# A change to a kernel

A Trainium2 kernel in raw Bass. Each change is traced through the code before it is run; then its result is given, and at the end why.

## The inputs

From the reference program:

~~~python
kernel_name = 'mk_seq_postln_d1_jaxref_r4_fa6ba5'
~~~

The reference program's inputs, by name, type and shape:

~~~text
L0_attn_x: float32 [8, 512, 512]
L0_attn_wq: float32 [512, 2048]
L0_attn_wk: float32 [512, 512]
L0_attn_wv: float32 [512, 512]
L0_attn_wo: float32 [2048, 512]
L0_ffn_gate_w: float32 [8, 512]
L0_ffn_W: float32 [512, 512]
L0_ffn_atoms: float32 [64, 4096]
L0_ffn_expert_atom_weights: float32 [8, 64]
L0_ffn_importance: float32 [8, 4096]
L0_ffn_mask_idx: int32 [4096]
~~~

## The kernel

This version passes the check below. Parts that the changes do not touch are left out, as marked.

~~~python
from contextlib import ExitStack
import concourse.bass as bass
from concourse import mybir
F32 = mybir.dt.float32
F32R = mybir.dt.float32r
BF16 = mybir.dt.bfloat16
I32 = mybir.dt.int32
U32 = mybir.dt.uint32
ALU = mybir.AluOpType
ACT = mybir.ActivationFunctionType
AX = mybir.AxisListType
P = 128
NB, T, DM = 8, 512, 512
H, HKV, HD = 16, 4, 128
G = H // HKV
C = DM // P
TT = T // P
NIT = NB * HKV
NE, NA, NS = 8, 64, 4096
NJ = NS // P
QUAD = 4
NT = NB * TT
# ... lines 23 to 25 left out
CAP = NB * T
ETILES = CAP // P
TILES = (2 * CAP + NE * (P - 1)) // P
GROUP = 4
TURNS = -(-TILES // GROUP)
JT = GROUP * TURNS
# ... lines 32 to 42 left out
class Routing:
    def __init__(self, sb, sem, psum, r_dram, x1_dram, table):
        self.psum, self.r_dram, self.x1_dram, self.table = psum, r_dram, x1_dram, table
        self.product8 = sb("route_product8", [P, 2, NE])
        self.stats = sb("route_stats", [P, 6])
# ... lines 48 to 55 left out
        self.gap = sb("route_gap", [P, 2])
        self.number = sb("route_number", [P, NE])
# ... lines 58 to 62 left out
        self.rank_i = sb("route_rank_i", [P, 2], I32)
        self.tile_i = sb("route_tile_i", [P, 2], I32)
        self.place_i = sb("route_place_i", [P, 2], I32)
# ... lines 66 to 77 stand in the diff
        self.s_var = sem("route_var")
        self.s_rstd_ready = sem("route_rstd_ready")
        self.s_x1_ready = sem("route_x1_ready")
        self.s_x1_out = sem("route_x1_out")
        self.s_gap_ready = sem("route_gap_ready")
        self.s_gap_exp = sem("route_gap_exp")
# ... lines 84 to 87 left out
        self.s_placed = sem("route_placed")
        self.s_token_copied = sem("route_token_copied")
# ... lines 90 to 93 left out
class First:
    def __init__(self, sb, sem):
# ... lines 96 to 102 left out
        self.s_w_in = [sem(f"weight_slot_{j}_loaded") for j in range(1 + G)]
# ... lines 104 to 107 left out
        self.s_xt, self.s_xt_hi, self.s_xt_lo = sem("xT_ready"), sem("xT_hi_ready"), sem("xT_lo_ready")
def build(nc, x, wq, wk, wv, wo, gate_w, w_ffn, atoms, eaw, importance, mask_idx, out):
    r_dram = nc.dram_tensor("attn_residual", (NT - TT, P, DM), F32, kind="Internal").ap()
# ... lines 111 to 117 stand in the diff
    wq_v = wq.rearrange("(c p) n -> p c n", p=P)
    wk_v = wk.rearrange("(c p) n -> p c n", p=P)
    wv_v = wv.rearrange("(c p) n -> p c n", p=P)
    wo_v = wo.rearrange("(h p) n -> p h n", p=P)
    with ExitStack() as top:
        def sem(name):
            return top.enter_context(nc.semaphore(name))
        ident = top.enter_context(nc.sbuf_tensor("ident", [P, P], F32))
# ... lines 126 to 128 left out
        psum = top.enter_context(nc.psum_tensor("psum", [P, 8, 512], F32))
# ... lines 130 to 133 left out
        s_passed = sem("waits_passed")
        def sb(name, shape, dt=F32):
            return top.enter_context(nc.sbuf_tensor(name, shape, dt))
        R = Routing(sb, sem, psum, r_dram, x1_dram, table)
        y_acc = top.enter_context(nc.sbuf_tensor("y_acc", [P, TT, DM], F32))
        with ExitStack() as early:
            def early_sb(name, shape, dt=F32):
                return early.enter_context(nc.sbuf_tensor(name, shape, dt))
            F = First(early_sb, sem)
            R.place_early(early_sb)
            expert_entries(nc, sem, psum, ident, ident_bf, causal_bf, lower, upper, ones, R, F, row_i, entry_sum, d_dram,
                           x_rows, wq_v, wk_v, wv_v, gate_w, w_ffn, atoms, eaw, importance, mask_idx)
            attention(nc, sem, s_passed, psum, ident, ident_bf, causal_bf, upper, ones, R, F, row_i, entry_sum, y_acc, x_rows,
                      r_store, d_dram, wq_v, wk_v, wo_v)
        experts(nc, sem, s_passed, psum, ident, upper, ones, R, y_acc, gate_w, d_dram, y_dram)
        combine(nc, sem, s_passed, R, y_dram, out_rows)
def route_load(sp, R, tt, row):
    wait_apart(sp, R.s_x1_out, 16 * (tt + 1), R.passed)
    wait_apart(sp, R.s_ranks_read, tt + 1, R.passed)
    sp.dma_start(R.rows[:], row).then_inc(R.s_rows_in, 16)
def route_store(sp, R, tt, row):
    wait_apart(sp, R.s_x1_ready, tt + 1, R.passed)
    sp.dma_start(row, R.rows[:]).then_inc(R.s_x1_out, 16)
def route_rstd(pool, R, tt):
    wait_apart(pool, R.s_var, tt + 1, R.passed)
# ... lines 159 to 170 stand in the diff
def route_ranks(pe, R, tt, upper, ones, bank):
    pe.wait_ge(R.s_chosen_ready, tt + 1)
    pe.wait_ge(R.s_ranks_read, tt + 1)
# ... lines 174 to 176 left out
def route_step(dve, R, tt, k, ins):
    ins.then_inc(R.s_chain, 1)
    wait_apart(dve, R.s_chain, tt * CHAIN + k, R.passed)
def route_variance(dve, R, tt):
# ... lines 181 to 183 left out
    dve.tensor_scalar(R.var_eps[:], R.mean_var[:, 1:2], EPS, None, ALU.add).then_inc(R.s_var, 1)
def route_normalize(dve, R, tt):
    dve.wait_ge(R.s_rstd_ready, tt + 1)
    dve.tensor_scalar(R.rows[:], R.rows[:], R.mean_var[:, 0:1], R.rstd[:], ALU.subtract, ALU.mult).then_inc(R.s_x1_ready, 1)
    dve.wait_ge(R.s_x1_ready, tt + 1)
def route_logits(dve, R, tt, experts):
    for e in experts:
        dve.tensor_tensor_reduce(R.product[:, e % 2], R.rows[:], R.gate[:, e], 1.0, 0.0, ALU.mult, ALU.add,
                                 R.logits[:, e:e + 1]).then_inc(R.s_chain, 1)
        if e:
            wait_apart(dve, R.s_chain, tt * CHAIN + 2 + e, R.passed)
def route_choose(dve, R, tt):
    step = lambda k, ins: route_step(dve, R, tt, k, ins)
    wait_apart(dve, R.s_chain, tt * CHAIN + 10, R.passed)
    step(11, dve.tensor_scalar(R.clipped[:], R.logits[:], 50.0, -50.0, ALU.min, ALU.max))
    step(12, dve.max(R.best[:], R.clipped[:]))
    dve.tensor_tensor(R.gap[:, 0:1], R.best[:, 1:2], R.best[:, 0:1], ALU.subtract).then_inc(R.s_gap_ready, 1)
    step(13, dve.max_index(R.best_at[:], R.best[:], R.clipped[:]))
    step(14, dve.tensor_copy(R.expert[:], R.best_at[:, 0:2]))
    for k in range(2):
        last = dve.tensor_scalar(R.chosen[:, k], R.number[:], R.expert[:, k:k + 1], None, ALU.is_equal)
    step(15, last)
    dve.tensor_tensor(R.chosen[:, 2], R.chosen[:, 0], R.chosen[:, 1], ALU.add).then_inc(R.s_chosen_ready, 1)
    dve.tensor_copy(R.experts[:, :, bass.ds(tt, 1)].rearrange("p k a -> p (k a)"), R.expert[:])
# ... lines 208 to 215 stand in the diff
    dve.tensor_copy(R.ranks[:], R.psum[:, bank, 0:NE]).then_inc(R.s_ranks_read, 1)
    wait_apart(dve, R.s_ranks_read, tt + 2, R.passed)
    step(18, dve.tensor_tensor(R.counts[:], R.counts[:], R.chosen[:, 2], ALU.add))
    for k in range(2):
        step(19 + k, dve.tensor_tensor_reduce(R.product8[:, k], R.ranks[:], R.chosen[:, k], 1.0, 0.0, ALU.mult, ALU.add,
# ... lines 221 to 227 left out
    dve.wait_ge(R.s_placed, 32 * (tt + 1))
    dve.tensor_tensor(R.place_tile[:], R.tile_f[:], R.place_i[:], ALU.add).then_inc(R.s_place_ready, 1)
# ... lines 230 to 232 left out
def split_slot(pool, F, j, k, passed):
    pool_round(pool, F.w_hi[:, j], F.w_raw[:, j]).then_inc(F.s_pool_step, 1)
    wait_apart(pool, F.s_pool_step, k + 1, passed)
    pool.tensor_tensor(F.w_lo[:, j], F.w_raw[:, j], F.w_hi[:, j].bitcast(F32), ALU.subtract).then_inc(F.s_w_split, 1)
def high_xT(act, F, psum, b, chunks):
    for c in chunks:
        act.wait_ge(F.s_xt, b * C + c + 1)
        act.copy(F.xT_hi[:, c], psum[:, (BANK_A, BANK_C)[c % 2], :]).then_inc(F.s_xt_hi, 1)
# ... lines 241 to 253 left out
def expert_entries(nc, sem, psum, ident, ident_bf, causal_bf, lower, upper, ones, R, F, row_i, entry_sum, d_dram, x_rows,
                   wq_v, wk_v, wv_v, gate_w, w_ffn, atoms, eaw, importance, mask_idx):
    with ExitStack() as ctx:
        def sb(name, shape, dt=F32):
            return ctx.enter_context(nc.sbuf_tensor(name, shape, dt))
        idx_i, idx_r_i, idx_c_i = sb("idx_i", [P, NJ], I32), sb("idx_r_i", [P, NJ], I32), sb("idx_c_i", [P, NJ], I32)
        idx_f, row_f, dup, gap_f = sb("idx_f", [P, NJ]), sb("row_f", [P, NJ]), sb("dup", [P, NJ]), sb("gap_f", [P, NJ])
# ... lines 261 to 267 stand in the diff
        atoms_sb, imp_sb = sb("atoms_sb", [NA, NS]), sb("imp_sb", [NE, NS])
        w_sb, wT = sb("w_sb", [P, TT, DM]), sb("wT", [P, C, DM])
        fill_sb = sb("fill_sb", [P, 2, DM * NE])
        s_const_step, s_const = sem("consts_step"), sem("consts_ready")
# ... lines 272 to 277 left out
        s_wT_pe, s_wT = sem("w_ffn_turned"), sem("w_ffnT_ready")
# ... lines 279 to 299 left out
        def _(pool):
            pool.dma_start(idx_i[:], mask_idx.rearrange("(p j) -> p j", p=P)).then_inc(s_idx_in, 16)
            pool.dma_start(eaw_sb[:], eaw).then_inc(s_eaw_in, 16)
            pool.dma_start(R.gate[:].rearrange("p e d -> p (e d)"),
                           gate_w.rearrange("e d -> (e d)").unsqueeze(0).broadcast_to([P, NE * DM])).then_inc(s_gate_in, 16)
            pool.memset(ident[:], 0.0).then_inc(s_const_step, 1)
# ... lines 306 to 313 left out
            pool.affine_select(out=ident[:], in_=ident[:], compare_op=ALU.not_equal, fill=1.0, base=0,
                               pattern=[[-1, P]], channel_multiplier=1).then_inc(s_const, 1)
            pool.affine_select(out=causal_bf[:], in_=causal_bf[:], compare_op=ALU.is_ge, fill=MASKED, base=0,
                               pattern=[[-1, P]], channel_multiplier=1).then_inc(s_const, 1)
            pool.affine_select(out=lower[:], in_=lower[:], compare_op=ALU.is_gt, fill=0.0, base=0,
                               pattern=[[-1, P]], channel_multiplier=1).then_inc(s_const, 1)
# ... lines 320 to 323 left out
            pool.iota(spare_i[:], pattern=[[0, 1]], base=DM * DM, channel_multiplier=1).then_inc(s_const, 1)
            pool.wait_ge(s_const, 4)
            pool.tensor_copy(ident_bf[:], ident[:]).then_inc(s_const, 1)
            pool.tensor_copy(R.number[:], number_i[:])
            halves = R.table.rearrange("(h p n) a -> h p (n a)", h=2, p=P // 2)
            for half in range(2):
                pool.dma_start(halves[half], zeros_i[0:P // 2]).then_inc(R.s_placed, 16)
            for c in range(C):
                pool.wait_ge(s_wT, c + 1)
                if c >= 2:
                    pool.wait_ge(s_fill_out[c % 2], 16)
                pool_round(pool, fill_sb[:, c % 2].rearrange("p (r e) -> p r e", e=NE),
                                 wT[:, c, :].unsqueeze(2).broadcast_to([P, DM, NE])).then_inc(s_fill, 1)
# ... lines 337 to 340 left out
            pool.wait_ge(R.s_placed, 32)
        @block.tensor
        def _(pe):
            pe.wait_ge(s_const, 5)
# ... lines 345 to 350 left out
            pe.transpose(psum[0:NA, 5, 64:64 + NE], eaw_e[:], ident[0:NE, 0:NE]).then_inc(s_mixT_pe, 1)
# ... lines 352 to 365 left out
            pe.wait_ge(s_wT, C)
# ... lines 367 to 384 left out
        def _(act):
# ... lines 386 to 388 left out
            act.activation(entry[:].rearrange("p j e -> p (j e)"), psum[:, 4, 0:NJ * NE], ACT.Exp,
                           scale=-1.0).then_inc(s_imp_e, 1)
            high_xT(act, F, psum, 0, range(C))
            act.wait_ge(F.s_wv_in, 16)
            act.copy(F.wv_hi[:], F.wo_raw[:, 0:C, :]).then_inc(F.s_wv_hi, 1)
        @block.vector
        def _(dve):
            chain = 0
            def after(ins):
                nonlocal chain
                chain += 1
                ins.then_inc(s_chain, 1)
                dve.wait_ge(s_chain, chain)
# ... lines 402 to 408 left out
            dve.tensor_scalar(idx_r_i[:], idx_i[:], SHIFT, None, ALU.logical_shift_right)
            after(dve.tensor_scalar(idx_c_i[:], idx_i[:], DM - 1, SHIFT, ALU.bitwise_and, ALU.logical_shift_left))
            dve.wait_ge(s_exp, 1)
# ... lines 412 to 420 stand in the diff
            after(dve.tensor_copy(spare_f[:], spare_i[:]))
            dve.tensor_scalar(gap_f[:], row_f[:], -1.0, spare_f[:, 0:1], ALU.mult, ALU.add).then_inc(s_gap, 1)
            flat = entry[:].rearrange("p j e -> p (j e)")
            dve.wait_ge(s_imp_e, 1)
            after(dve.tensor_scalar(flat, flat, 1.0, None, ALU.add))
            after(dve.reciprocal(flat, flat))
            low_xT(dve, F, psum, 0, range(C))
            dve.wait_ge(s_mixed, 1)
            dve.tensor_tensor(flat, psum[:, 6, 0:NJ * NE], flat, ALU.mult).then_inc(s_entry, 1)
# ... lines 430 to 432 left out
            for q in range(NJ // QUAD):
# ... lines 434 to 442 left out
                dve.tensor_tensor(same_lower[:, q % 2], same[:, q % 2], lower[:].unsqueeze(1).broadcast_to([P, QUAD, P]),
                                  ALU.mult).then_inc(s_same_lower, 1)
# ... lines 445 to 454 left out
def wait_apart(eng, semaphore, count, passed):
    eng.wait_ge(semaphore, count)
    eng.sem_inc(passed, 1)
# ... lines 458 to 470 left out
def attention(nc, sem, s_passed, psum, ident, ident_bf, causal_bf, upper, ones, R, F, row_i, entry_sum, y_acc, x_rows, r_store,
              d_dram, wq_v, wk_v, wo_v):
    with ExitStack() as ctx:
        def sb(name, shape, dt=F32):
            return ctx.enter_context(nc.sbuf_tensor(name, shape, dt))
# ... lines 476 to 490 left out
        row_now = sb("row_now", [P, 1], I32)
        entry_now = sb("entry_now", [P, NE])
        s_wo_in = [sem(f"wo_head_{h}_loaded") for h in range(G)]
# ... lines 494 to 498 left out
        s_norm = sem("probs_normalized")
# ... lines 500 to 508 left out
        s_y, s_y_acc = sem("y_tiles_ready"), sem("y_tiles_added")
# ... lines 510 to 512 left out
        def _(sp):
# ... lines 514 to 525 left out
            def iteration(b, g, it, kind, route):
                if route:
                    wait_apart(sp, s_r_out, 16 * b, s_passed)
# ... lines 529 to 542 left out
                if kind == "batch":
                    wait_apart(sp, s_y_acc, TT + (it + 1) * TT, s_passed)
                    sp.dma_start(r_store[bass.ds(b, 1)].rearrange("a p t d -> (a p) t d"), y_acc[:]).then_inc(s_r_out, 16)
                    wait_apart(sp, s_seed, b + 2, s_passed)
                    wait_apart(sp, s_xt, (b + 2) * C, s_passed)
                    sp.dma_start(x_in[:], x_rows[bass.ds(next_batch(b), 1)].rearrange("a p t d -> (a p) t d")).then_inc(s_x_in, 16)
# ... lines 549 to 553 left out
            sp.wait_ge(R.s_x1_out, 16 * (NT - TT + 1))
        @block.gpsimd
        def _(pool):
            def split_v(g, k):
                src = v_raw[:, :, bass.ds(g * HD, HD)]
                pool.tensor_copy(v_hi[:], src).then_inc(s_pool_step, 1)
                wait_apart(pool, s_pool_step, k + 1, s_passed)
                pool.tensor_tensor(v_lo[:], src, v_hi[:].bitcast(F32), ALU.subtract).then_inc(s_vg, 1)
            def split_wo(h, it, k):
                wait_apart(pool, s_wo_in[h], 16 * (it + 1), s_passed)
                pool_round(pool, wo_hi[:, h], wo_raw[:, h]).then_inc(s_pool_step, 1)
                wait_apart(pool, s_pool_step, k + 1, s_passed)
                pool.tensor_tensor(wo_lo[:, h], wo_raw[:, h], wo_hi[:, h].bitcast(F32), ALU.subtract).then_inc(s_wo, 1)
            def normalize(n, buf):
                wait_apart(pool, s_inv, n + 1, s_passed)
# ... lines 569 to 572 left out
                last.then_inc(s_norm, 1)
            def slot(it_next, j, k):
                wait_apart(pool, s_w_in[j], 16 * (it_next + 1), s_passed)
                if j == 0:
                    wait_apart(pool, s_k, it_next, s_passed)
                else:
                    wait_apart(pool, s_q, (it_next - 1) * G + j, s_passed)
# ... lines 580 to 586 left out
            STEPS = 1 + G + 1 + G
# ... lines 588 to 782 left out
        def _(act):
# ... lines 784 to 795 left out
            def pT(n, units):
                for u in units:
                    a, z = UNIT[u]
                    act.wait_ge(s_pt, 3 * n + u + 1)
                    act.copy(pT_hi[:, a:z], psum[:, BANKS_PT[u], 0:z - a]).then_inc(s_pt_hi, 1)
# ... lines 801 to 808 left out
            def kT(it):
                act.wait_ge(s_k, it + 1)
                act.copy(kT_hi[:], psum[:, BANK_A, :]).then_inc(s_k_hi, 1)
            def oT(n, h):
                act.wait_ge(s_o, n + 1)
                act.copy(oT_hi[:, h], psum[:, BANK_B, :]).then_inc(s_o_hi, 1)
            def v(b):
                for t in range(TT):
                    act.wait_ge(s_v, b * TT + t + 1)
                    act.copy(v_raw[:, t], psum[:, (BANK_C, BANK_B)[t % 2], :]).then_inc(s_v_raw, 1)
# ... lines 819 to 856 left out
        def _(dve):
# ... lines 858 to 865 left out
            def inverse(n, buf):
                dve.wait_ge(s_exp, 3 * n + 3)
                dve.reciprocal(row_inv[:, buf], row_sum[:, buf]).then_inc(s_inv, 1)
# ... lines 869 to 883 left out
            def qT(n, buf):
                dve.wait_ge(s_q_hi, n + 1)
                dve.scalar_tensor_tensor(out=qT_lo[:, buf], in0=psum[:, BANK_A, :], scalar=SCALE,
                                         in1=qT_hi[:, buf].bitcast(F32), op0=ALU.mult, op1=ALU.subtract).then_inc(s_q_lo, 1)
# ... lines 888 to 893 left out
            def add_rows(it, t):
                dve.wait_ge(s_y, it * TT + t + 1)
                dve.tensor_tensor(y_acc[:, t], psum[:, (BANK_C, BANK_B)[t % 2], :], y_acc[:, t], ALU.add).then_inc(s_y_acc, 1)
# ... lines 897 to 951 left out
def experts(nc, sem, s_passed, psum, ident, upper, ones, R, rows, gate_w, d_dram, y_dram):
    LAST = NT - TT
    with ExitStack() as ctx:
        def sb(name, shape, dt=F32):
            return ctx.enter_context(nc.sbuf_tensor(name, shape, dt))
        d_hi, d_lo = sb("d_hi", [P, C, NE, DM], F32R), sb("d_lo", [P, C, NE, DM], F32R)
        STAGES = 3
# ... lines 959 to 965 stand in the diff
        tile_expert, tile_start, tile_step = sb("tile_expert", [P, JT]), sb("tile_start", [P, JT]), sb("tile_step", [P, JT])
        tile_expert_i, tile_number_i = sb("tile_expert_i", [P, JT], I32), sb("tile_number_i", [P, JT], I32)
        behind, behind_tiles = sb("behind", [P, NE, JT]), sb("behind_tiles", [P, NE, JT])
        row, row_step = sb("row", [P, 2 * NT]), sb("row_step", [P, 2 * NT])
        gate_rows, gateT = sb("gate_rows", [NE, DM]), sb("gateT", [P, C, NE])
        x1T, logitsT = sb("x1T", [P, C, TT * P]), sb("logitsT", [NE, TT * P])
        stats, mean_var, var_eps = sb("last_stats", [P, TT, 6]), sb("last_mean_var", [P, TT, 2]), sb("last_var_eps", [P, TT])
        rstd, halves = sb("last_rstd", [P, TT]), sb("minus_halves", [P, TT])
        clipped, best = sb("last_clipped", [P, TT, NE]), sb("last_best", [P, TT, 8])
        best_at, gap, share_sum = sb("last_best_at", [P, TT, 8], U32), sb("last_gap", [P, 2, TT]), sb("last_share_sum", [P, TT])
        expert, chosen = sb("last_expert", [P, TT, 2]), sb("last_chosen", [P, 3, TT, NE])
        before = sb("chosen_before", [P, TT + 1, NE])
        ranks, rank, product8 = sb("last_ranks", [P, TT, NE]), sb("last_rank", [P, TT, 2]), sb("last_product8", [P, TT, 2, NE])
        rank_i, tile_i, place_i = sb("last_rank_i", [P, TT, 2], I32), sb("last_tile_i", [P, TT, 2], I32), sb("last_place_i", [P, TT, 2], I32)
        tile_f, place_tile = sb("last_tile_f", [P, TT, 2]), sb("last_place_tile", [P, TT, 2], I32)
        s_d_in = [sem(f"d_stage_{k}_loaded") for k in range(STAGES)]
        s_d_hi, s_d_lo, s_d_lo_pool = sem("d_hi_ready"), sem("d_lo_ready"), sem("d_lo_pool_ready")
# ... lines 983 to 989 stand in the diff
        s_y_out = [sem(f"expert_rows_{k}_stored") for k in range(GROUP)]
        s_gate_in, s_var, s_rstd, s_x1, s_x1_out = (sem("gate_rows_loaded"), sem("last_variances_ready"),
# ... lines 992 to 994 left out
        s_gap, s_gap_exp = sem("last_gaps_ready"), sem("last_gaps_exped")
        s_chosen, s_ranked, s_place, s_halves = (sem("last_chosen_ready"), sem("last_ranks_ready"),
# ... lines 997 to 1005 left out
        def _(sp):
            sp.dma_start(gate_rows[:], gate_w).then_inc(s_gate_in, 16)
            weights = d_dram[0:DM * DM, :].rearrange("(c p h r) e -> c h p (r e)", c=C, p=P, h=2)
            for q in range(PARTS):
# ... lines 1010 to 1012 left out
                sp.dma_start(stage[:, q % STAGES], weights[q // 2, q % 2]).then_inc(s_d_in[q % STAGES], 16)
                if q == 3:
# ... lines 1015 to 1021 stand in the diff
                    sp.dma_start(y_dram[bass.ds((i * GROUP + k) * P, P), :], y_rows[:, k]).then_inc(s_y_out[k], 16)
            for k in range(GROUP):
                sp.wait_ge(s_y_out[k], 16 * (TURNS + 1))
        @block.gpsimd
        def _(pool):
# ... lines 1027 to 1031 left out
            for q in range(PARTS):
# ... lines 1033 to 1036 left out
                if q == PARTS // 2 - 1:
                    pool.wait_ge(s_place, 1)
                    for t in range(TT):
# ... lines 1040 to 1046 stand in the diff
            pool.wait_ge(s_tiles, 1)
            with pool.Fori(0, TURNS) as i:
                for k in range(GROUP):
# ... lines 1050 to 1056 stand in the diff
                                            ).then_inc(s_tok_in[k], 16)
        @block.tensor
        def _(pe):
            pe.wait_ge(s_gate_in, 16)
            for c in range(C):
                last = pe.transpose(psum[:, 1, c * NE:(c + 1) * NE], gate_rows[:, c * P:(c + 1) * P], ident[0:NE, 0:NE])
            last.then_inc(s_gate, 1)
            pe.wait_ge(s_x1, TT)
# ... lines 1065 to 1077 left out
            pe.wait_ge(s_chosen, 2)
# ... lines 1079 to 1090 left out
            def multiply(j, k):
# ... lines 1092 to 1100 left out
                last.then_inc(s_y, 1)
# ... lines 1102 to 1114 left out
        def _(act):
            for q in range(PARTS):
                act.wait_ge(s_d_in[q % STAGES], 16 * (q // STAGES + 1))
                for e in range(NE):
                    act.copy(place(d_hi, q, e), part(q, e)).then_inc(s_d_hi, 1)
                if q == 0:
                    for c in range(C):
                        act.wait_ge(s_x1T_pe, c + 1)
                        act.copy(x1T[:, c], psum[:, 4 + c, :]).then_inc(s_x1T, 1)
                if q == 2:
                    act.wait_ge(s_gap, 1)
                    act.activation(gap[:, 1], gap[:, 0], ACT.Exp).then_inc(s_gap_exp, 1)
            def high(j, k):
                act.wait_ge(s_turn, GROUP + j + 1)
                act.copy(xT_hi[:, k % 2].rearrange("p c n -> p (c n)"), psum[:, 2 + k % 2, :]).then_inc(s_hi, 1)
            def turn_of_loop(i, more):
                for k in range(GROUP):
                    j = i * GROUP + k
                    if k < GROUP - 1 or more:
# ... lines 1134 to 1140 stand in the diff
            turn_of_loop(TURNS - 1, False)
        @block.vector
        def _(dve):
            steps = 0
            def after(ins):
                nonlocal steps
                steps += 1
                ins.then_inc(s_step, 1)
                dve.wait_ge(s_step, steps)
            for k in range(GROUP):
                dve.memset(row[:, k:k + 1], 0.0).then_inc(s_y_out[k], 16)
            dve.memset(row_step[:], 0.0).then_inc(s_turn, GROUP)
# ... lines 1153 to 1158 left out
            dve.tensor_scalar(var_eps[:], mean_var[:, :, 1], EPS, None, ALU.add).then_inc(s_var, 1)
            dve.wait_ge(s_rstd, 1)
            for t in range(TT):
                dve.tensor_scalar(rows[:, t], rows[:, t], mean_var[:, t, 0:1], rstd[:, t:t + 1], ALU.subtract,
                                  ALU.mult).then_inc(s_x1, 1)
            dve.wait_ge(s_x1, TT)
# ... lines 1165 to 1181 left out
            dve.tensor_tensor(gap[:, 0], best[:, :, 1], best[:, :, 0], ALU.subtract).then_inc(s_gap, 1)
# ... lines 1183 to 1186 left out
            for t in range(TT):
                for k in range(2):
                    last = dve.tensor_scalar(chosen[:, k, t], R.number[:], expert[:, t, k:k + 1], None, ALU.is_equal)
            after(last)
            after(dve.tensor_tensor(chosen[:, 2], chosen[:, 0], chosen[:, 1], ALU.add))
            after(dve.tensor_copy(before[:, 0], R.counts[:]))
            for t in range(TT):
                after(dve.tensor_tensor(before[:, t + 1], before[:, t], chosen[:, 2, t], ALU.add))
            dve.tensor_copy(share_sum[:], gap[:, 0]).then_inc(s_chosen, 2)
# ... lines 1196 to 1201 stand in the diff
                for k in range(2):
                    last = dve.tensor_tensor_reduce(product8[:, t, k], ranks[:, t], chosen[:, k, t], 1.0, 0.0, ALU.mult,
                                                    ALU.add, rank[:, t, k:k + 1])
# ... lines 1205 to 1208 left out
            after(dve.scalar_tensor_tensor(out=tile_f[:], in0=expert[:], scalar=float(ETILES), in1=tile_i[:],
                                           op0=ALU.mult, op1=ALU.add))
            dve.tensor_tensor(place_tile[:], tile_f[:], place_i[:], ALU.add).then_inc(s_place, 1)
# ... lines 1212 to 1222 stand in the diff
            after(dve.tensor_scalar(tiles_i[:], counts_i[:], P_SHIFT, None, ALU.logical_shift_right))
            after(dve.tensor_copy(tiles[:], tiles_i[:]))
            after(dve.tensor_copy(ends[:, 0:1], tiles[:, 0:1]))
            for e in range(1, NE):
                after(dve.tensor_tensor(ends[:, e:e + 1], ends[:, e - 1:e], tiles[:, e:e + 1], ALU.add))
# ... lines 1228 to 1233 left out
            dve.tensor_tensor(behind_tiles[:], behind[:], tiles[:].unsqueeze(2).broadcast_to([P, NE, JT]),
                              ALU.mult).then_inc(s_behind, 1)
            after(dve.tensor_reduce(tile_expert[:], behind[:].rearrange("p e j -> p j e"), AX.X, ALU.add))
            dve.wait_ge(s_behind, 1)
            after(dve.tensor_reduce(tile_start[:], behind_tiles[:].rearrange("p e j -> p j e"), AX.X, ALU.add))
            lows(6)
            after(dve.tensor_scalar(tile_expert[:], tile_expert[:], float(NE - 1), None, ALU.min))
            after(dve.tensor_tensor(tile_step[:], tile_at[:], tile_start[:], ALU.subtract))
            after(dve.tensor_scalar(tile_step[:], tile_step[:], float(ETILES - 1), None, ALU.min))
            after(dve.scalar_tensor_tensor(out=tile_number_i[:], in0=tile_expert[:], scalar=float(ETILES),
# ... lines 1244 to 1251 stand in the diff
                for k in range(GROUP):
                    low(i * GROUP + k, k)
            flat = R.experts[:].rearrange("p k t -> p (k t)")
            after(dve.tensor_scalar(starts[:], starts[:], float(P), None, ALU.mult))
            after(dve.tensor_copy(row[:], R.all_ranks[:].rearrange("p k t -> p (k t)")))
            for e in range(NE):
                after(dve.tensor_scalar(row_step[:], flat, float(e), starts[:, e:e + 1], ALU.is_equal, ALU.mult))
                after(dve.tensor_tensor(row[:], row[:], row_step[:], ALU.add))
            after(dve.tensor_copy(R.row_i[:], row[:]))
def combine(nc, sem, s_passed, R, y_dram, out_rows):
    BUF = 4
    PAIRS = NT // 2
    OUTER = PAIRS // BUF
# ... lines 1265 to 1304 stand in the diff
        def _(pool):
            def gather(u, k):
                wait_apart(pool, s_used, 2 * u + 2, s_passed)
                for c in range(2):
                    pool.tensor_copy(row_now[:, k, c], R.row_i[:, bass.ds(c * NT + u * 2, 2)]).then_inc(s_row_now, 1)
                wait_apart(pool, s_row_now, 2 * u + 2, s_passed)
                for t in range(2):
                    for c, y in enumerate((y0, y1)):
                        pool.indirect_dma_start(out=y[:, k, t], out_offset=None, in_=y_dram,
                                                in_offset=bass.IndirectOffsetOnAxis(ap=row_now[:, k, c, t:t + 1], axis=0)
                                                ).then_inc(s_y[k], 16)
            def rstd_of(u, k):
                wait_apart(pool, s_var, u + 1, s_passed)
                pool.tensor_tensor(rstd[:, k], var_eps[:, k], halves[:], ALU.pow).then_inc(s_rstd, 1)
            def pairs(i, more):
                for k in range(BUF):
                    if k < BUF - 3 or more:
                        gather(i * BUF + k + 3, (k + 3) % BUF)
                    rstd_of(i * BUF + k, k)
# ... lines 1324 to 1326 left out
                gather(k, k)
            with pool.Fori(0, OUTER - 1) as i:
                pairs(i, True)
# ... lines 1330 to 1396 stand in the diff
                        total(u + 1, 0, i + 1)
                    shift_of(u, k)
            with dve.Fori(0, OUTER - 1) as i:
                pairs(i, True)
            pairs(OUTER - 1, False)
# ... lines 1402 to 1422 left out
~~~

## The check

Each version is built for the chip and then run in the instruction-level simulator with its race detector on. The run must end, and the outputs must be finite and agree with the reference within bounds. A version can fail by a data race, a semaphore race, a deadlock, NaN or inf, wrong values, a read of memory that it has not written, or a refusal by the build. The simulator fills memory that was never written with NaN and refuses most reads of bytes that still belong to an earlier tile.

## Change 1, to the kernel above

~~~diff
--- before.py
+++ after.py
@@ -66,12 +66,11 @@
         self.tile_f = sb("route_tile_f", [P, 2])
         self.place_tile = sb("route_place_tile", [P, 2], I32)
         self.tokens = sb("route_tokens", [P, NT], I32)
-        self.token_now = sb("route_token_now", [P, 1], I32)
+        self.slot = sb("route_slot", [P, 2, 2], I32)
         self.share_sum = sb("route_share_sum", [P, 1])
         self.row_i = sb("route_row_i", [P, 2 * NT], I32)
         self.experts = sb("route_experts", [P, 2, NT])
         self.all_ranks = sb("route_all_ranks", [P, 2, NT])
-        self.shares = sb("route_shares", [P, 2, NT])
         self.passed = sem("route_waits_passed")
         self.s_rows_in = sem("route_rows_in")
         self.s_chain = sem("route_chain")
@@ -111,7 +110,7 @@
     d_dram = nc.dram_tensor("expert_weights", (DM * DM + P, NE), F32, kind="Internal").ap()
     x_rows = x.rearrange("b (t p) d -> b p t d", p=P)
     x1_dram = nc.dram_tensor("x1", (NT * P, DM), F32, kind="Internal").ap()
-    table = nc.dram_tensor("expert_tokens", (NE * CAP, 1), I32, kind="Internal").ap()
+    table = nc.dram_tensor("expert_slots", (NE * CAP, 2), I32, kind="Internal").ap()
     y_dram = nc.dram_tensor("expert_rows", (JT * P, DM), F32, kind="Internal").ap()
     r_store = r_dram.rearrange("(b t) p d -> b p t d", t=TT)
     out_rows = out.rearrange("b (t p) d -> (b t) p d", p=P)
@@ -159,12 +158,13 @@
     pool.tensor_tensor(R.rstd[:], R.var_eps[:], R.minus_half[:], ALU.pow).then_inc(R.s_rstd_ready, 1)
 def route_place(pool, R, tt):
     wait_apart(pool, R.s_placed, 32 * (tt + 1), R.passed)
-    pool.tensor_copy(R.token_now[:], R.tokens[:, bass.ds(tt, 1)]).then_inc(R.s_token_copied, 1)
-    wait_apart(pool, R.s_token_copied, tt + 1, R.passed)
+    for k in range(2):
+        pool.tensor_copy(R.slot[:, k, 0:1], R.tokens[:, bass.ds(tt, 1)]).then_inc(R.s_token_copied, 1)
+    wait_apart(pool, R.s_token_copied, 2 * tt + 2, R.passed)
     wait_apart(pool, R.s_place_ready, tt + 1, R.passed)
     for k in range(2):
         pool.indirect_dma_start(out=R.table, out_offset=bass.IndirectOffsetOnAxis(ap=R.place_tile[:, k:k + 1], axis=0),
-                                in_=R.token_now[:], in_offset=None).then_inc(R.s_placed, 16)
+                                in_=R.slot[:, k], in_offset=None).then_inc(R.s_placed, 16)
 def route_exp(act, R, tt):
     act.wait_ge(R.s_gap_ready, tt + 1)
     act.activation(R.gap[:, 1:2], R.gap[:, 0:1], ACT.Exp).then_inc(R.s_gap_exp, 1)
@@ -208,8 +208,9 @@
     dve.wait_ge(R.s_gap_exp, tt + 1)
     step(16, dve.tensor_scalar(R.share_sum[:], R.gap[:, 1:2], 1.0, None, ALU.add))
     step(17, dve.reciprocal(R.share_sum[:], R.share_sum[:]))
-    dve.tensor_copy(R.shares[:, 0, bass.ds(tt, 1)], R.share_sum[:])
-    dve.tensor_tensor(R.shares[:, 1, bass.ds(tt, 1)], R.share_sum[:], R.gap[:, 1:2], ALU.mult)
+    dve.wait_ge(R.s_placed, 32 * (tt + 1))
+    dve.tensor_copy(R.slot[:, 0, 1:2].bitcast(F32), R.share_sum[:])
+    dve.tensor_tensor(R.slot[:, 1, 1:2].bitcast(F32), R.share_sum[:], R.gap[:, 1:2], ALU.mult)
 def route_locate(dve, R, tt, bank):
     step = lambda k, ins: route_step(dve, R, tt, k, ins)
     dve.wait_ge(R.s_ranked, tt + 1)
@@ -261,7 +262,7 @@
         spare_i, spare_f = sb("spare_i", [P, 1], I32), sb("spare_f", [P, 1])
         entry = sb("entry", [P, NJ, NE])
         same, same_lower = sb("same", [P, 2, QUAD, P]), sb("same_lower", [P, 2, QUAD, P])
-        zeros_i = sb("zeros_i", [P, NE * ETILES], I32)
+        zeros_i = sb("zeros_i", [P, 2 * NE * ETILES], I32)
         number_i = sb("number_i", [P, NE], I32)
         small = sb("small", [NE, 4])
         eaw_sb, eaw_e, eawT = sb("eaw_sb", [NE, NA]), sb("eaw_e", [NE, NA]), sb("eawT", [NA, NE])
@@ -412,9 +413,14 @@
             after(dve.reciprocal(small[:, 2:3], small[:, 1:2]))
             dve.tensor_scalar(eaw_e[:], eaw_e[:], small[:, 2:3], None, ALU.mult).then_inc(s_mix, 1)
             after(dve.tensor_tensor(row_f[:], idx_r_i[:], idx_c_i[:], ALU.add))
+            dve.wait_ge(s_const, 1)
             for c in range(C):
                 dve.wait_ge(s_wT_pe, c + 1)
-                dve.tensor_copy(wT[:, c], psum[:, c, :]).then_inc(s_wT, 1)
+                if c:
+                    dve.tensor_copy(wT[:, c, 0:c * P], psum[:, c, 0:c * P])
+                if c < C - 1:
+                    dve.tensor_copy(wT[:, c, (c + 1) * P:], psum[:, c, (c + 1) * P:])
+                dve.tensor_tensor(wT[:, c, c * P:(c + 1) * P], psum[:, c, c * P:(c + 1) * P], ident[:], ALU.add).then_inc(s_wT, 1)
             dve.wait_ge(s_mixT_pe, 1)
             dve.tensor_copy(eawT[:], psum[0:NA, 5, 64:64 + NE]).then_inc(s_mixT, 1)
             dve.wait_ge(s_const, 4)
@@ -959,7 +965,8 @@
         stage = sb("stage", [P, STAGES, DM * NE // 2])
         token_rows, y_rows = stage[:, 0].rearrange("p (k d) -> p k d", d=DM), stage[:, 1].rearrange("p (k d) -> p k d", d=DM)
         xT_hi, xT_lo = sb("tokT_hi", [P, 2, C, P], F32R), sb("tokT_lo", [P, 2, C, P], F32R)
-        token_ids, ids_now = sb("token_ids", [P, NE * ETILES], I32), sb("ids_now", [P, GROUP], I32)
+        slots, ids_now = sb("slots", [P, NE * ETILES, 2], I32), sb("ids_now", [P, GROUP], I32)
+        share_now, last_slot = sb("share_now", [P, GROUP]), sb("last_slot", [P, TT, 2, 2], I32)
         tile_at_i, tile_at = sb("tile_at_i", [P, JT], I32), sb("tile_at", [P, JT])
         counts_i, tiles_i, tiles = sb("counts_i", [P, NE], I32), sb("tiles_i", [P, NE], I32), sb("tiles", [P, NE])
         ends, starts = sb("ends", [P, NE]), sb("starts", [P, NE])
@@ -983,7 +990,7 @@
         s_ids_in, s_tile_at, s_counts, s_tiles = (sem("token_ids_loaded"), sem("tile_numbers_ready"),
                                                   sem("expert_counts_ready"), sem("expert_tiles_ready"))
         s_step, s_behind = sem("dve_step_experts"), sem("behind_ready")
-        s_ids_now = sem("ids_copied")
+        s_ids_now, s_share_now = sem("ids_copied"), sem("shares_copied")
         s_tok_in = [sem(f"token_rows_{k}_loaded") for k in range(GROUP)]
         s_turn, s_hi, s_lo = sem("tokens_turned"), sem("tokT_hi_ready"), sem("tokT_lo_ready")
         s_y, s_y_sb = sem("expert_rows_ready"), sem("expert_rows_copied")
@@ -1015,7 +1022,7 @@
                     sp.wait_ge(s_x1, TT)
                     sp.dma_start(R.x1_dram[LAST * P:, :].rearrange("(t p) d -> p t d", p=P), rows[:]).then_inc(s_x1_out, 16)
             sp.wait_ge(R.s_placed, 32 * (NT + 1))
-            sp.dma_start(token_ids[:], R.table.rearrange("(p n) a -> p (n a)", p=P)).then_inc(s_ids_in, 16)
+            sp.dma_start(slots[:].rearrange("p n a -> p (n a)"), R.table.rearrange("(p n) a -> p (n a)", p=P)).then_inc(s_ids_in, 16)
             with sp.Fori(0, TURNS) as i:
                 for k in range(GROUP):
                     wait_apart(sp, s_y_sb, i * GROUP + k + 1, s_passed)
@@ -1040,7 +1047,7 @@
                         for k in range(2):
                             pool.indirect_dma_start(
                                 out=R.table, out_offset=bass.IndirectOffsetOnAxis(ap=place_tile[:, t, k:k + 1], axis=0),
-                                in_=R.tokens[:, LAST + t:LAST + t + 1], in_offset=None).then_inc(R.s_placed, 16)
+                                in_=last_slot[:, t, k], in_offset=None).then_inc(R.s_placed, 16)
             pool.wait_ge(s_ids_in, 16)
             pool.wait_ge(s_x1_out, 16)
             pool.wait_ge(s_d_lo, sum(DVE_E))
@@ -1050,7 +1057,7 @@
                     j = i * GROUP + k
                     number = pool.value_load(tile_number_i[0:1, bass.ds(j, 1)], min_val=0, max_val=NE * ETILES - 1)
                     wait_apart(pool, s_turn, j + 1, s_passed)
-                    pool.tensor_copy(ids_now[:, k:k + 1], token_ids[:, bass.ds(number, 1)]).then_inc(s_ids_now, 1)
+                    pool.tensor_copy(ids_now[:, k:k + 1], slots[:, bass.ds(number, 1), 0]).then_inc(s_ids_now, 1)
                     wait_apart(pool, s_ids_now, j + 1, s_passed)
                     pool.indirect_dma_start(out=token_rows[:, k], out_offset=None, in_=R.x1_dram,
                                             in_offset=bass.IndirectOffsetOnAxis(ap=ids_now[:, k:k + 1], axis=0)
@@ -1134,7 +1141,8 @@
                         high(j + 1, (k + 1) % GROUP)
                     act.wait_ge(s_y, j + 1)
                     act.wait_ge(s_y_out[k], 16 * (i + 1))
-                    act.copy(y_rows[:, k], psum[:, 4 + k, :]).then_inc(s_y_sb, 1)
+                    act.wait_ge(s_share_now, j + 1)
+                    act.activation(y_rows[:, k], psum[:, 4 + k, :], ACT.Copy, scale=share_now[:, k:k + 1]).then_inc(s_y_sb, 1)
             high(0, 0)
             with act.Fori(0, TURNS - 1) as i:
                 turn_of_loop(i, True)
@@ -1196,6 +1204,13 @@
             for k in range(2):
                 dve.tensor_copy(R.experts[:, k, LAST:NT], expert[:, :, k])
             lows(2)
+            dve.wait_ge(s_gap_exp, 1)
+            after(dve.tensor_scalar(share_sum[:], gap[:, 1], 1.0, None, ALU.add))
+            after(dve.reciprocal(share_sum[:], share_sum[:]))
+            dve.tensor_copy(last_slot[:, :, 0, 1].bitcast(F32), share_sum[:])
+            dve.tensor_tensor(last_slot[:, :, 1, 1].bitcast(F32), share_sum[:], gap[:, 1], ALU.mult)
+            for k in range(2):
+                dve.tensor_copy(last_slot[:, :, k, 0], R.tokens[:, LAST:NT])
             dve.wait_ge(s_ranked, 1)
             after(dve.tensor_copy(ranks[:].rearrange("p t e -> p (t e)"), psum[:, 0, 0:TT * NE]))
             for t in range(TT):
@@ -1212,11 +1227,6 @@
             for k in range(2):
                 dve.tensor_copy(R.all_ranks[:, k, LAST:NT], rank[:, :, k])
             lows(3)
-            dve.wait_ge(s_gap_exp, 1)
-            after(dve.tensor_scalar(share_sum[:], gap[:, 1], 1.0, None, ALU.add))
-            after(dve.reciprocal(share_sum[:], share_sum[:]))
-            dve.tensor_copy(R.shares[:, 0, LAST:NT], share_sum[:])
-            dve.tensor_tensor(R.shares[:, 1, LAST:NT], share_sum[:], gap[:, 1], ALU.mult)
             lows(4)
             dve.wait_ge(s_counts, 1)
             after(dve.tensor_scalar(counts_i[:], psum[:, 1, 0:NE], float(P - 1), None, ALU.add))
@@ -1244,8 +1254,11 @@
                                            in1=tile_step[:], op0=ALU.mult, op1=ALU.add))
             dve.tensor_copy(tile_expert_i[:], tile_expert[:]).then_inc(s_tiles, 1)
             lows(7)
+            dve.wait_ge(s_ids_in, 16)
             def low(j, k):
+                number = dve.value_load(tile_number_i[0:1, bass.ds(j, 1)], min_val=0, max_val=NE * ETILES - 1)
                 dve.wait_ge(s_hi, j + 1)
+                dve.tensor_copy(share_now[:, k:k + 1], slots[:, bass.ds(number, 1), 1].bitcast(F32)).then_inc(s_share_now, 1)
                 dve.tensor_tensor(xT_lo[:, k % 2].rearrange("p c n -> p (c n)"), psum[:, 2 + k % 2, :],
                                   xT_hi[:, k % 2].rearrange("p c n -> p (c n)").bitcast(F32), ALU.subtract).then_inc(s_lo, 1)
             with dve.Fori(0, TURNS) as i:
@@ -1265,40 +1278,28 @@
     with ExitStack() as ctx:
         def sb(name, shape, dt=F32):
             return ctx.enter_context(nc.sbuf_tensor(name, shape, dt))
-        x1, y0, y1 = sb("c_x1", [P, BUF, 2, DM]), sb("c_y0", [P, BUF, 2, DM]), sb("c_y1", [P, BUF, 2, DM])
-        first, z, y_out = sb("c_first", [P, BUF, 2, DM]), sb("c_z", [P, BUF, 2, DM]), sb("c_out", [P, BUF, 2, DM])
-        row_now, share = sb("c_row_now", [P, BUF, 2, 2], I32), sb("c_share", [P, BUF, 2, 2])
+        y0, y1 = sb("c_y0", [P, BUF, 2, DM]), sb("c_y1", [P, BUF, 2, DM])
+        z, y_out = sb("c_z", [P, BUF, 2, DM]), sb("c_out", [P, BUF, 2, DM])
+        row_now = sb("c_row_now", [P, BUF, 2, 2], I32)
         stats, mean_var, var_eps = sb("c_stats", [P, 2, 2, 6]), sb("c_mean_var", [P, BUF, 2, 2]), sb("c_var_eps", [P, BUF, 2])
         rstd, shift = sb("c_rstd", [P, BUF, 2]), sb("c_shift", [P, BUF, 2])
         halves = sb("c_minus_half", [P, 2])
-        s_x1 = [sem(f"c_x1_{k}_loaded") for k in range(BUF)]
         s_y = [sem(f"c_rows_{k}_loaded") for k in range(BUF)]
-        s_row_now, s_used, s_share, s_first = sem("c_row_copied"), sem("c_rows_used"), sem("c_share_ready"), sem("c_first_ready")
+        s_row_now, s_used = sem("c_row_copied"), sem("c_rows_used")
         s_step, s_var, s_rstd, s_shift, s_norm = (sem("c_step"), sem("c_var_ready"), sem("c_rstd_ready"),
                                                   sem("c_shift_ready"), sem("c_normalized"))
         s_out = [sem(f"c_out_{k}_stored") for k in range(BUF)]
         s_halves = sem("c_minus_half_ready")
         block = ctx.enter_context(nc.Block())
-        x1_pairs = R.x1_dram.rearrange("(u t p) d -> u p t d", t=2, p=P)
         out_pairs = out_rows.rearrange("(u t) p d -> u p t d", t=2)
         @block.sync
         def _(sp):
-            def load(u, k):
-                wait_apart(sp, s_used, 2 * u + 2, s_passed)
-                sp.dma_start(x1[:, k], x1_pairs[bass.ds(u, 1)].rearrange("a p t d -> (a p) t d")).then_inc(s_x1[k], 16)
             def store(u, k):
                 wait_apart(sp, s_norm, 2 * u + 2, s_passed)
                 sp.dma_start(out_pairs[bass.ds(u, 1)].rearrange("a p t d -> (a p) t d"), y_out[:, k]).then_inc(s_out[k], 16)
-            for k in range(2):
-                load(k, k)
-            def pairs(i, more):
+            with sp.Fori(0, OUTER) as i:
                 for k in range(BUF):
-                    if k < BUF - 2 or more:
-                        load(i * BUF + k + 2, (k + 2) % BUF)
                     store(i * BUF + k, k)
-            with sp.Fori(0, OUTER - 1) as i:
-                pairs(i, True)
-            pairs(OUTER - 1, False)
             for k in range(BUF):
                 sp.wait_ge(s_out[k], 16 * (OUTER + 1))
         @block.gpsimd
@@ -1330,67 +1331,42 @@
             pairs(OUTER - 1, False)
         @block.scalar
         def _(act):
-            def weigh(u, k, i):
-                act.wait_ge(s_share, u + 1)
-                act.wait_ge(s_y[k], 64 * (i + 1))
-                for t in range(2):
-                    act.activation(first[:, k, t], y0[:, k, t], ACT.Copy, scale=share[:, k, 0, t:t + 1]).then_inc(s_first, 1)
             def normalize(u, k, i):
                 act.wait_ge(s_shift, 2 * u + 2)
                 act.wait_ge(s_out[k], 16 * (i + 1))
                 for t in range(2):
                     act.activation(y_out[:, k, t], z[:, k, t], ACT.Identity, bias=shift[:, k, t:t + 1],
                                    scale=rstd[:, k, t:t + 1]).then_inc(s_norm, 1)
-            weigh(0, 0, 0)
-            weigh(1, 1, 0)
-            def pairs(i, more):
+            with act.Fori(0, OUTER) as i:
                 for k in range(BUF):
-                    if k < BUF - 2:
-                        weigh(i * BUF + k + 2, k + 2, i)
-                    elif more:
-                        weigh(i * BUF + k + 2, k + 2 - BUF, i + 1)
                     normalize(i * BUF + k, k, i)
-            with act.Fori(0, OUTER - 1) as i:
-                pairs(i, True)
-            pairs(OUTER - 1, False)
         @block.vector
         def _(dve):
-            STEPS = 6
-            def shares(u, k):
-                dve.tensor_copy(share[:, k], R.shares[:, :, bass.ds(u * 2, 2)]).then_inc(s_share, 1)
+            STEPS = 4
             def total(u, k, i):
-                dve.wait_ge(s_x1[k], 16 * (i + 1))
+                dve.wait_ge(s_y[k], 64 * (i + 1))
                 for t in range(2):
-                    dve.wait_ge(s_first, 2 * u + t + 1)
-                    dve.tensor_tensor(first[:, k, t], first[:, k, t], x1[:, k, t], ALU.add).then_inc(s_step, 1)
-                for t in range(2):
-                    wait_apart(dve, s_step, STEPS * u + 1 + t, s_passed)
-                    dve.scalar_tensor_tensor(out=z[:, k, t], in0=y1[:, k, t], scalar=share[:, k, 1, t:t + 1], in1=first[:, k, t],
-                                             op0=ALU.mult, op1=ALU.add).then_inc(s_used, 1)
+                    dve.tensor_tensor(z[:, k, t], y0[:, k, t], y1[:, k, t], ALU.add).then_inc(s_used, 1)
                 for t in range(2):
                     wait_apart(dve, s_used, 2 * (BUF + u) + t + 1, s_passed)
                     dve.bn_stats(stats[:, k % 2, t], z[:, k, t]).then_inc(s_step, 1)
                 for t in range(2):
-                    wait_apart(dve, s_step, STEPS * u + 3 + t, s_passed)
+                    wait_apart(dve, s_step, STEPS * u + 1 + t, s_passed)
                     dve.bn_aggr(mean_var[:, k, t], stats[:, k % 2, t]).then_inc(s_step, 1)
-                wait_apart(dve, s_step, STEPS * u + 6, s_passed)
+                wait_apart(dve, s_step, STEPS * u + 4, s_passed)
                 dve.tensor_scalar(var_eps[:, k], mean_var[:, k, :, 1], EPS, None, ALU.add).then_inc(s_var, 1)
             def shift_of(u, k):
                 dve.wait_ge(s_rstd, u + 1)
                 for t in range(2):
                     dve.scalar_tensor_tensor(out=shift[:, k, t:t + 1], in0=mean_var[:, k, t, 0:1], scalar=-1.0,
                                              in1=rstd[:, k, t:t + 1], op0=ALU.mult, op1=ALU.mult).then_inc(s_shift, 1)
-            dve.memset(x1[:, 0], 0.0).then_inc(s_used, 2 * BUF)
+            dve.memset(stats[:], 0.0).then_inc(s_used, 2 * BUF)
             for k in range(BUF):
                 dve.memset(y_out[:, k, 0, 0:1], 0.0).then_inc(s_out[k], 16)
-            for k in range(2):
-                shares(k, k)
             total(0, 0, 0)
             def pairs(i, more):
                 for k in range(BUF):
                     u = i * BUF + k
-                    if k < BUF - 2 or more:
-                        shares(u + 2, (k + 2) % BUF)
                     if k < BUF - 1:
                         total(u + 1, k + 1, i)
                     elif more:
~~~

### Trace

1. The diff in order.
   - Routing: `token_now` becomes `slot [P,2,2]` I32; `shares` goes.
   - `table` becomes (32768, 2).
   - `route_place`: two token copies, `s_token_copied` doubled, scatter from `R.slot[:, k]`.
   - `route_choose`: a new wait on `s_placed`; shares are written into `R.slot`.
   - `zeros_i` is doubled.
   - wT fill: `ident` added on diagonal blocks, with a wait on `s_const` 1.
   - `experts`: `slots`, `share_now`, `last_slot`, `s_share_now`; the table load, last scatters and id copy are re-indexed; the ACT copy is scaled; the last shares move to before `s_ranked`; `low` loads a register and copies a share.
   - `combine`: x1, first, share, `s_x1`, `s_share`, `s_first`, the `weigh` calls and the loads go. `total` becomes y0+y1, STEPS is 4, and the memset moves to `stats`.

2. Table shapes. NE*CAP = 8*4096 = 32768 rows of 2. With h=2, p=64, n=256 the zero fill needs 512 words per partition, and `zeros_i` has 2*256 = 512. The reload with p=128 gives n=256, which is `slots [P,256,2]`. A scatter source `R.slot[:, k]` is [P,2], one table row. The shapes agree.

3. `R.slot` reuse. Pool waits for `s_placed` at 32*(tt+1) before the token copies, and DVE has the same wait before the shares. For tt=0 the two zero DMAs give 32; for tt=1 the first scatters give 64; for tt=27 the wait is 896. Each is a full count, and tt's scatters wait for `s_place_ready` tt+1, which DVE raises after the share writes. `s_token_copied` is 2 per tile and the wait is 2*tt+2. Could the earlier DVE wait deadlock? `route_rstd(tt+1)` must run before DVE reaches choose(tt+1); if pool issues `route_place(tt)` before it, the wait is met. The pool's calling order is left out, so no fault is shown.

4. Diagonal fill. For c=0, columns 128:512 are copied and 0:128 get ident. For c=1, 0:128 and 256:512 are copied and 128:256 get ident. For c=3, 0:384 are copied and 384:512 get ident. All 512 columns are written, the last instruction carries `s_wT`, and pool reads after it. PE passed `s_const` 5 before producing `s_wT_pe`, so ident is complete. Both operands are fp32, one PSUM and one SBUF input, which is legal. Since 1/(1+e) + e/(1+e) = 1, the weighted sum of x1(W+I) restores x1. The mathematics holds as long as the unseen entry scatter accumulates, which the existing w_ffn fill suggests.

5. Last tiles. Is `gap[:, 1]` ready without DVE going further? ACT reaches q=2 using stage 2's first load, then `s_gap` 1, both independent of lows(3), so no cycle. `last_slot` gets both share words and both token words before `s_place`, and pool waits for `s_place` 1. `s_placed` totals 32 + 28*32 + 8*16 = 1056 = 32*33, matching sp's wait.

6. `share_now`. DVE waits for `s_ids_in` 16 before the loop; that load needs `s_place` and the fills, nothing after lows(7). `tile_number_i` was written under `after`. RAW: ACT waits for `s_share_now` j+1 (1 at j=0, 37 at j=36, 72 at j=71). WAR: DVE write j reuses column k last read by ACT at j-4. It waits for `s_hi` j+1. ACT issues high(j) before the output of j-1 and after the output of j-2, and ScalarE is strict FIFO, so output j-4 has ended. Closed. Copy with a [P,1] scale pointer is legal for ScalarE and was used by `weigh`.

7. Unused slots hold token 0 and share 0.0, so they give finite rows. Net growth is about 1 KiB in `experts` and 1 KiB in the entries block; the totals cannot be formed from the printed lines.

8. `combine`, semaphores. The memset on `stats` gives `s_used` 8. `total(0)` raises it to 9 and 10; bn_stats waits for 9 and 10. STEPS: bn_stats give 4u+1 and 4u+2, bn_aggr 4u+3 and 4u+4, and the waits match. `gather(4,0)` waits for `s_used` 10, after `total(0)` has read y0 and y1 slot 0. `s_y[k]` gets 4*16 = 64 per trip, awaited in full. The y buffers are safe.

9. `combine`, among the waits that left with the removed blocks: `dve.wait_ge(s_x1[k], ...)` and `dve.wait_ge(s_first, 2 * u + t + 1)`. What did `s_first` order besides its data? ACT used to issue weigh(u) during step u-2, after normalize(u-3) and normalize(u-4). So `s_first` for u also told DVE that ACT had finished reading `z[:, k]`, `shift[:, k]` and `rstd[:, k]` of u-4. That was the only ACT to DVE path in this block.

10. Does another path remain? Take u=4, k=0, i=1. DVE: total(4) waits for `s_y[0]` 128, then writes `z[:, 0, t]` from `y0 + y1`. `s_y[0]` 128 comes from pool's gather(4,0), which waits for `s_used` 10 and `s_row_now` 10, from DVE and pool. Pool's rstd_of waits for `s_var`, from DVE. DVE's shift_of waits for `s_rstd`, from pool. `s_used` and `s_step` come from DVE itself. ACT's normalize(0) reads `z[:, 0, t]` after `s_shift` 2 and `s_out[0]` 16, and raises only `s_norm`, which only sp awaits; sp's store raises `s_out`, which only ACT awaits during the loop. Nothing leads from ACT back to DVE or pool.

11. So `z[:, 0]` is read by ACT for pair 0 and overwritten by DVE for pair 4 with no order. If ACT stalls on `s_out[k]` in a later trip (for instance normalize(4) waiting for store 0), DVE and pool can go on past it. The same holds for `shift[:, 0]` rewritten by shift_of(4) and `rstd[:, 0]` rewritten by pool's rstd_of(4), against normalize(0)'s pointer operands. At the last trip, total(15) against normalize(11) is the same case.

12. Weighing: the earlier hunks close on printed lines, apart from the unseen pool order and space. The missing ordering in `combine` lies wholly in printed code and holds for every pair from u=4 on. Nothing in it stops the run or yields an unwritten read. The forecast is a data race reported on `z`, or on `shift` or `rstd`, in `combine`.

Verdict before the run: it fails with a data race (chance of passing: 5 in 100).

### Result

The version failed with a data race.

~~~text
RaceCondition: Single-core race (core 0)
WRITE(last_share_sum) without proper synchronization with prior op WRITE(last_share_sum) which is DVE instruction #2844, but this WRITE is only synchronized with DVE instructions through #2843.
Prior Instruction I-7794 : DVE TensorCopy out=[dt.float32@last_share_sum_set:[[4, 128], [1, 4]]] in=[dt.float32@last_gap_set:[[8, 128], [1, 4]]]  update:S[last_chosen_ready]+=2
Current Instruction I-7806 : DVE TensorScalarPtr wait:S[last_gaps_exped]>=1 out=[dt.float32@last_share_sum_set:[[4, 128], [1, 4]]] in=[dt.float32@last_gap_set+4:[[8, 128], [1, 4]], 1] op0=AluOpType.add reverse0=False op1=AluOpType.bypass reverse1=False apply_transpose=False is_tensor_scalar_addr=False is_scalar_tensor_tensor=False is_tensor_tensor_scan=False negate_second_output=False  update:S[dve_step_experts]++1
~~~

## Trying a fix

The message names two DVE writes of `last_share_sum`: I-7794, the copy that raises `last_chosen_ready` by 2 (DVE #2844), and I-7806, the moved `tensor_scalar(share_sum[:], ...)`. DVE is known complete only through #2843. The change moved the share lines ahead of `after(dve.tensor_copy(ranks...` and the later `after` steps, whose waits used to cover the copy. `s_gap_exp` comes from ACT and was released before that copy. A repair must await the copy; `s_chosen` 2 is its own signal, so the shares stay early. The same slip, a lost incidental wait, stands in `combine` (steps 9 to 11): `total` overwrites `z` unordered with ACT. Awaiting `s_out[k]` at 16 * (i + 1) covers `z`, then `shift`, and `rstd` through `s_var`.

~~~diff
--- before.py
+++ after.py
@@ -1205,4 +1205,5 @@
                 dve.tensor_copy(R.experts[:, k, LAST:NT], expert[:, :, k])
             lows(2)
+            dve.wait_ge(s_chosen, 2)
             dve.wait_ge(s_gap_exp, 1)
             after(dve.tensor_scalar(share_sum[:], gap[:, 1], 1.0, None, ALU.add))
@@ -1346,4 +1347,5 @@
             def total(u, k, i):
                 dve.wait_ge(s_y[k], 64 * (i + 1))
+                dve.wait_ge(s_out[k], 16 * (i + 1))
                 for t in range(2):
                     dve.tensor_tensor(z[:, k, t], y0[:, k, t], y1[:, k, t], ALU.add).then_inc(s_used, 1)
~~~

The copy supplies exactly 2, so the first wait closes the double write. In `combine` the seed gives 16 for the first trip; afterwards the count needs the store of pair u-4, which follows both its `normalize` reads. That pair's `shift_of` is issued before `total(u)`, so no cycle forms, and store u raises the semaphore only after the wait. Left-out pool order, the entry fill's rounding and the space total remain risks, but smaller ones. Chance of passing: 82 in 100.

The patched version passed the check.

The run confirms that both waits together pass; neither hunk was tested alone, so the `combine` race stays unproven, and the patched version was not run on a chip. `s_chosen` 2 is exact. `s_out[k]` orders more than needed: `total` now awaits the store of pair u-4, not just its `normalize`, and gives up that overlap. "was released before that copy" is inexact: `s_gap` is raised before the copy; ACT's `s_gap_exp` may come later.

## Why change 1 failed

Before the change, the write stood after `dve.wait_ge(s_ranked, 1)` too. PE issues `pe.wait_ge(s_chosen, 2)`. The line that raises `s_ranked` is left out; if it stands behind that wait, `s_ranked` already carried the copy's completion back to DVE.

The rule, from the message, is that program order on DVE does not count as completion between two writes.

On a chip this pair is probably harmless: the Trainium skill's Vector engine page describes a drain after each instruction, and measured that one intervening DVE instruction removes even a stale read. The two `R.experts` copies stand between. That page measured no write after write, and this was not run on a chip.

The trace in hindsight. The outcome was reached by a wrong cause: steps 9 to 11 found the `z` race in `combine`, while the message names `last_share_sum`. Step 5 examined the moved block for a cycle and for the filling of `last_slot`, and missed the pair.

Step 12, "the earlier hunks close on printed lines", is false: the `share_sum` pair is open. Step 9, "the only ACT to DVE path in this block", is false: sp's `store` awaited `s_norm` before a later `load` raised `s_x1[k]`, which DVE awaited.

The second fault is likely real, between engines; no message names it. The patched version lacks it by the printed lines: from the second trip on, the awaited `s_out[k]` is raised by a store that itself waited for both increments of normalize(u-4).

Steps 3, 4 and 7 rested on left-out lines.

To carry over. When a block is moved ahead of a wait on the same engine, check each buffer it reads or writes for an earlier access, where at least one of the two is a write, whose completion only the waits now behind the block carried back. When loads or stages are removed, list the indirect orderings their semaphores carried, not only their data.
